# A change to a kernel

A Trainium2 kernel in Tile for eight cores. Each change is traced through the code before it is run; then its result is given, and at the end why.

## The inputs

From the reference program:

~~~python
kernel_name = 'mk_conv_seq_d1_conv_nchw192_cba063'
_drawn_inputs = setup_float32
def setup_float32(seed: int = 0):
    np.random.seed(seed)
    _w = jnp.asarray
    def _rec_inputs():
        import jax
        import jax.numpy as jnp
        _gk = jax.random.key(0)
        x = 7.572e-06 + 1 * jax.random.normal(jax.random.fold_in(_gk, 1), (16, 192, 56, 56), jnp.float32)
        return x
    x = _rec_inputs()
    def _L0_conv_setup():
        import jax, jax.numpy as jnp
        import numpy as np
        DIM = 192
        WIN = 7
        HEADS = 6
        SHIFT = 3
        HID = 4 * DIM
        def _ln(x, w, b, eps=1e-05):
            m = jnp.mean(x, axis=-1, keepdims=True)
            v = jnp.var(x, axis=-1, keepdims=True)
            return (x - m) * jax.lax.rsqrt(v + eps) * w + b
        key = jax.random.key(0)
        ks = jax.random.split(key, 8)
        B, C, H, W = (16, DIM, 56, 56)
        s = lambda k, shape, fan: jax.random.normal(k, shape, jnp.float32) * (1.0 / np.sqrt(fan))
        return {'x': jax.random.normal(ks[0], (B, C, H, W), jnp.float32), 'norm1_w': jnp.ones((C,), jnp.float32), 'norm1_b': jnp.zeros((C,), jnp.float32), 'qkv_w': s(ks[1], (3 * C, C), C), 'qkv_b': jnp.zeros((3 * C,), jnp.float32), 'proj_w': s(ks[2], (C, C), C), 'proj_b': jnp.zeros((C,), jnp.float32), 'norm2_w': jnp.ones((C,), jnp.float32), 'norm2_b': jnp.zeros((C,), jnp.float32), 'fc1_w': s(ks[3], (HID, C), C), 'fc1_b': jnp.zeros((HID,), jnp.float32), 'fc2_w': s(ks[4], (C, HID), HID), 'fc2_b': jnp.zeros((C,), jnp.float32)}
    _L0_conv_all = _L0_conv_setup()
    _L0_conv_in = {k: v for k, v in _L0_conv_all.items() if k in ('norm1_w', 'norm1_b', 'qkv_w', 'qkv_b', 'proj_w', 'proj_b', 'norm2_w', 'norm2_b', 'fc1_w', 'fc1_b', 'fc2_w', 'fc2_b', )}
    del _L0_conv_all
    return {
        "x": x,
        "L0_conv_norm1_w": _L0_conv_in["norm1_w"],
        "L0_conv_norm1_b": _L0_conv_in["norm1_b"],
        "L0_conv_qkv_w": _L0_conv_in["qkv_w"],
        "L0_conv_qkv_b": _L0_conv_in["qkv_b"],
        "L0_conv_proj_w": _L0_conv_in["proj_w"],
        "L0_conv_proj_b": _L0_conv_in["proj_b"],
        "L0_conv_norm2_w": _L0_conv_in["norm2_w"],
        "L0_conv_norm2_b": _L0_conv_in["norm2_b"],
        "L0_conv_fc1_w": _L0_conv_in["fc1_w"],
        "L0_conv_fc1_b": _L0_conv_in["fc1_b"],
        "L0_conv_fc2_w": _L0_conv_in["fc2_w"],
        "L0_conv_fc2_b": _L0_conv_in["fc2_b"],
    }
def setup_float32(seed=0):
    import zlib
    import numpy as np
    out = dict(_drawn_inputs(seed))
    spreads = {'L0_conv_norm1_w': (1.0, 0.2),
     'L0_conv_norm1_b': (0.0, 0.1),
     'L0_conv_qkv_b': (0.0, 0.1),
     'L0_conv_proj_b': (0.0, 0.1),
     'L0_conv_norm2_w': (1.0, 0.2),
     'L0_conv_norm2_b': (0.0, 0.1),
     'L0_conv_fc1_b': (0.0, 0.1),
     'L0_conv_fc2_b': (0.0, 0.1)}
    factors = {}
    for name, (base, spread) in spreads.items():
        noise = np.random.default_rng([zlib.crc32(name.encode()), seed]).standard_normal(out[name].shape)
        drawn = base * np.exp(spread * noise) if base else spread * noise
        out[name] = jnp.asarray(drawn.astype(out[name].dtype))
    for name, factor in factors.items():
        out[name] = (out[name] * factor).astype(out[name].dtype)
    return out
def setup_inputs():
    return {k: jnp.asarray(v).astype(jnp.bfloat16) for k, v in setup_float32(0).items()}
~~~

## The kernel

This version passes the check below. Parts that the changes do not touch are left out, as marked.

~~~python
from concourse import mybir
from concourse.libnrt import PhysicalAddress, get_dma_mask_from_physical, logical_to_physical_core_id
from concourse.masks import make_identity
ACT = mybir.ActivationFunctionType
ALU = mybir.AluOpType
ET = mybir.EngineType
BF = mybir.dt.bfloat16
F32 = mybir.dt.float32
AX = mybir.AxisListType
C, HID, NU, T, WT = 192, 768, 8, 392, 49
ROWS = [0, 7, 1, 2, 3, 4, 5, 6]
EPS = 1e-5
TINY = 2.0**-62
SAFE = 2.0**34
def input_shard_spec():
    return {"x": (("core_a", "core_b", "hbm"), None, None, None)}
def kernel(tc, ins, outs):
    nc = tc.nc
    out = outs[0]
    sizes = [3] * (NU - 1) + [1] * 3
    recv = [nc.dram_tensor(f"recv{k}", [8, 128, n * T], BF, kind="Internal") for k, n in enumerate(sizes)]
    redo = [nc.dram_tensor(f"redo{u}", [8, 128, 3 * T], BF, kind="Internal") for u in range(NU)]
# ... lines 23 to 25 left out
    ):
        votes = cpool.tile([128, 8, 8], BF, name="votes")
        with tc.collective(
            replica_groups=[list(range(8))],
            shared_outs=[votes[:]] + [r[:, :, :] for r in recv + redo],
            sems=len(sizes) + 2,
        ) as tcc:
            Kernel(tc, ins, out, recv, redo, votes, tcc, cpool, work).run()
class Kernel:
    def __init__(self, tc, ins, out, recv, redo, votes, tcc, cpool, work):
        self.tc, self.nc, self.out, self.recv, self.tcc = tc, tc.nc, out, recv, tcc
        self.ins = {k.replace("L0_conv_", ""): v for k, v in ins.items()}
        self.cpool, self.work, self.redo, self.votes, self.slow = cpool, work, redo, votes, False
    def const(self, shape, dt, name):
        return self.cpool.tile(shape, dt, name=name)
    def pieces(self, u):
        w = ROWS[u]
        return [(0, 7 * w + 3, 7)] if w < 7 else [(0, 52, 4), (4, 0, 3)]
    def load_x(self, u):
        nc, x = self.nc, self.ins["x"]
        t = self.const([128, 3, T], BF, f"x{u}")
        pieces = self.pieces(u)
        for d, r0, n in pieces:
# ... lines 49 to 52 left out
            for b in range(2):
                (nc.scalar if u == 0 and b == 0 else nc.sync).dma_start(
                    out=t[64 * b : 64 * b + 64, 2, d * 56 : (d + n) * 56],
                    in_=x[b, 128:192, r0 : r0 + n, :].rearrange("c h w -> c (h w)"),
                )
        self.x[u] = t
    def row(self, name, n, q):
        t = self.const([1, n], BF, f"{name}_row")
        q.dma_start(out=t[:], in_=self.ins[name][:].rearrange("(o c) -> o c", o=1))
        return t
    def rowbc(self, name, q):
        t = self.const([128, C], BF, f"{name}_bc")
        v = self.ins[name]
        q.dma_start(out=t[:], in_=v[:].rearrange("(o c) -> o c", o=1).broadcast_to([128, C]))
        return t
    def column(self, dst, row, lo, n, start=True):
        self.nc.tensor.matmul(dst, lhsT=row[0:1, lo : lo + n], rhs=self.ones[0:1, 0:1], start=start, stop=True)
    def consts(self):
        nc = self.nc
        self.ones = self.const([128, 128], BF, "ones")
        nc.gpsimd.memset(self.ones[:], 1.0)
        self.eps = self.const([128, 1], F32, "eps")
        nc.gpsimd.memset(self.eps[:], EPS)
        self.tiny = self.const([128, 1], F32, "tiny")
        nc.gpsimd.memset(self.tiny[:], TINY)
        self.guard = [self.const([128, 3, T], BF, f"guard{i}") for i in range(2)]
        for t in self.guard:
            nc.gpsimd.memset(t[:], 0.0)
        self.ident = self.const([128, 128], BF, "ident")
        make_identity(nc, self.ident[:])
        self.oh = []
        for b in range(2):
            z = self.const([128, 128], BF, f"oh{b}")
            nc.gpsimd.memset(z[:], 0.0)
            nc.gpsimd.memset(z[:, 64 * b : 64 * b + 64], 1.0)
            self.oh.append(z)
        self.obd = self.const([128, 128], BF, "obd")
        nc.gpsimd.memset(self.obd[:], 0.0)
        for b in range(2):
            nc.gpsimd.memset(self.obd[64 * b : 64 * b + 64, 64 * b : 64 * b + 64], 1.0)
    def consts2(self):
        nc = self.nc
        self.cen = []
        for i, n in enumerate((128, 64)):
            e = self.const([128, 256], F32, f"cen{i}")
            nc.gpsimd.memset(e[:], -1.0 / C)
            self.cen.append(e)
        g = nc.gpsimd
        g.tensor_tensor(self.cen[0][:, 0:128], self.cen[0][:, 0:128], self.ident[:], ALU.add)
        for k in (128, 192):
            g.tensor_tensor(self.cen[1][0:64, k : k + 64], self.cen[1][0:64, k : k + 64], self.ident[0:64, 0:64], ALU.add)
        self.wqA = self.const([128, 576], BF, "wqA")
        self.wqR = [self.const([128, 576], BF, f"wqR{b}") for b in range(2)]
        nc.gpsimd.memset(self.wqR[0][64:128, :], 0.0)
        nc.gpsimd.memset(self.wqR[1][0:64, :], 0.0)
        self.xnbuf = []
        for i in range(2):
            pair = self.const([128, 16, 64], BF, f"xnA{i}"), self.const([128, 8, 64], BF, f"xnR{i}")
            for t in pair:
                nc.gpsimd.memset(t[:, :, WT:64], 0.0)
            self.xnbuf.append(pair)
    def consts3(self):
        nc = self.nc
        self.wpRA = [self.const([128, 128], BF, f"wpRA{b}") for b in range(2)]
        self.wpAR = [self.const([128, 128], BF, f"wpAR{b}") for b in range(2)]
        self.wpRR = self.const([128, 128], BF, "wpRR")
        for t in (*self.wpRA, *self.wpAR, self.wpRR):
            nc.gpsimd.memset(t[:], 0.0)
        self.w1A = self.const([128, HID], BF, "w1A")
        self.w1R = self.const([128, HID], BF, "w1R")
    def loads(self):
        nc, ins = self.nc, self.ins
        wq = ins["qkv_w"]
        A, S = nc.scalar, nc.sync
        r = [self.const([128, C], BF, f"wq_raw{i}") for i in range(3)]
        rv = self.const([96, 2, C], BF, "wv_raw")
        self.load_x(0)
        A.dma_start(out=r[0][:], in_=wq[0:128, :])
        self.n1w = self.row("norm1_w", C, A)
        A.dma_start(out=r[1][:], in_=wq[192:320, :])
        A.dma_start(out=r[2][0:64, :], in_=wq[128:192, :])
        S.dma_start(out=r[2][64:128, :], in_=wq[320:384, :])
        S.dma_start(out=rv[:], in_=wq[384:576, :].rearrange("(t p) c -> p t c", p=96))
        self.n1b = self.row("norm1_b", C, S)
        self.bq_row = self.row("qkv_b", 576, S)
        self.wq_raw, self.wv_raw = r, rv
        self.load_x(1)
        self.wp_raw = self.const([96, 2, C], BF, "wp_raw")
        S.dma_start(out=self.wp_raw[:], in_=ins["proj_w"][:, :].rearrange("(t p) c -> p t c", p=96))
        self.pb_row = self.row("proj_b", C, S)
        self.w1_raw = self.const([128, 6, C], BF, "w1_raw")
        S.dma_start(out=self.w1_raw[:], in_=ins["fc1_w"][:, :].rearrange("(t p) c -> p t c", p=128))
        self.n2w, self.n2b = self.row("norm2_w", C, S), self.rowbc("norm2_b", S)
        self.b1_row = self.row("fc1_b", HID, S)
        self.load_x(2)
        self.w2_raw = self.const([96, 2, HID], BF, "w2_raw")
        S.dma_start(out=self.w2_raw[:], in_=ins["fc2_w"][:, :].rearrange("(t p) c -> p t c", p=96))
        self.b2_row = self.row("fc2_b", C, S)
        for u in range(3, NU):
            self.load_x(u)
    def flip(self, psA, psR, w, n):
        idn = self.ident[0:n, 0:n]
        self.nc.tensor.matmul(psA, lhsT=w[:, 0:128], rhs=idn, start=True, stop=True)
        for b in range(2):
            self.nc.tensor.matmul(
                psR[64 * b : 64 * b + 64], lhsT=w[:, 128:C], rhs=idn, start=True, stop=True, tile_position=(0, 64 * b)
            )
    def prep_qkv_a(self):
        nc, V = self.nc, self.nc.vector
        self.wT = [self.const([128, 576], BF, f"wT{i}") for i in range(2)]
        cols = self.dense()
# ... lines 164 to 174 left out
        A, R = self.dense(), self.dense()
# ... lines 176 to 179 left out
        A = self.dense()
# ... lines 181 to 184 left out
    def prep_qkv_w(self, o):
        nc, V, wT, cw = self.nc, self.nc.vector, self.wT, self.cw
        n = o.stop - o.start
        A, R = self.dense(), self.dense()
        for ps, cs in ((A, slice(0, 128)), (R, slice(128, 256))):
            nc.tensor.matmul(ps[:, 0:n], lhsT=cw[0][:, cs], rhs=wT[0][:, o], start=True, stop=False)
            nc.tensor.matmul(ps[:, 0:n], lhsT=cw[1][0:64, cs], rhs=wT[1][0:64, o], start=False, stop=True)
        nc.scalar.copy(self.wqA[:, o], A[:, 0:n])
        V.tensor_copy(self.wqR[0][0:64, o], R[0:64, 0:n])
        nc.scalar.copy(self.wqR[1][64:128, o], R[64:128, 0:n])
    def prep_qkv_b(self):
        nc, V, wT = self.nc, self.nc.vector, self.wT
# ... lines 197 to 215 left out
    def prep_proj(self):
        nc, work, V, ident = self.nc, self.work, self.nc.vector, self.ident
        self.wpc = []
        for ct in range(2):
            ps = self.dense()
            for i in range(2):
                src, o = self.wp_raw[:, i, :], slice(96 * i, 96 * i + 96)
                for p, cs in (((0, slice(0, 128)),), ((0, slice(128, C)), (64, slice(128, C))))[ct]:
                    m = cs.stop - cs.start
                    nc.tensor.matmul(
                        ps[p : p + m, o], lhsT=src[:, cs], rhs=ident[0:96, 0:96], start=True, stop=True,
                        tile_position=(0, p),
                    )
            s = work.tile([128, 1], F32, name="pp_s")
            V.tensor_reduce(s[:], ps[:, 0:C], AX.X, ALU.add)
            V.tensor_scalar(s[:], s[:], -1.0 / C, None, ALU.mult)
            w = self.const([128, C], BF, f"wpc{ct}")
            V.tensor_scalar(w[:], ps[:, 0:C], s[:], None, ALU.add)
            self.wpc.append(w)
        wA, wR = self.wpc
        for b in range(2):
            h = slice(64 * b, 64 * b + 64)
            nc.gpsimd.tensor_copy(self.wpRA[b][h, :], wR[h, 0:128])
            nc.gpsimd.tensor_copy(self.wpAR[b][:, h], wA[:, 128:C])
            nc.gpsimd.tensor_copy(self.wpRR[h, h], wR[h, 128:C])
    def prep_proj_b0(self):
        nc, V, ident = self.nc, self.nc.vector, self.ident
        bv = self.const([96, 2], BF, "bv")
        for i in range(2):
            V.tensor_copy(bv[:, i : i + 1], self.bq[3 + i][0:96, :])
        wraw = self.const([96, 2, C], BF, "wpT96")
        for ct in range(2):
            ps = self.dense()
            for i in range(2):
                nc.tensor.matmul(
                    ps[0:96, 96 * i : 96 * i + 96], lhsT=self.wp_raw[:, i, 96 * ct : 96 * ct + 96],
                    rhs=ident[0:96, 0:96], start=True, stop=True,
                )
            nc.scalar.copy(wraw[:, ct, :], ps[0:96, 0:C])
        self.bv, self.wraw = bv, wraw
    def prep_proj_b1(self):
        nc, V, bv, wraw = self.nc, self.nc.vector, self.bv, self.wraw
        bvp = self.dense()
        for j, (lo, n, parts) in enumerate(((0, 128, (0,)), (128, 64, (0, 64)))):
            for p in parts:
# ... lines 261 to 263 left out
                nc.tensor.matmul(
                    dst, lhsT=self.pb_row[0:1, lo : lo + n], rhs=self.ones[0:1, 0:1], start=False, stop=True
                )
        full = self.const([128, 2], F32, "pb_full")
# ... lines 268 to 271 left out
    def prep_proj_b2(self):
        nc, work, V = self.nc, self.work, self.nc.vector
        full, fullb = self.pb_full
        ps = self.dense()
        nc.tensor.matmul(ps[:, 0:1], lhsT=self.ones[:, :], rhs=fullb[:, 0:1], start=True, stop=False)
        nc.tensor.matmul(ps[:, 0:1], lhsT=self.ones[0:64, :], rhs=fullb[0:64, 1:2], start=False, stop=True)
        mean = work.tile([128, 1], F32, name="pp_mean")
        V.tensor_scalar(mean[:], ps[:, 0:1], -1.0 / C, None, ALU.mult)
        pb = self.const([128, 2], F32, "pb")
        V.tensor_scalar(pb[:], full[:], mean[:], None, ALU.add)
        self.pb = [pb[:, 0:1], pb[:, 1:2]]
    def prep_fc1_b(self):
        nc, work, V = self.nc, self.work, self.nc.vector
        self.b1 = self.const([128, 6], F32, "b1")
        self.b1_dot = self.const([128, 6], F32, "b1_dot")
        ps = self.dense()
        self.column(ps[:, 0:1], self.n2w, 0, 128)
        for p in (0, 64):
            self.column(ps[p : p + 64, 1:2], self.n2w, 128, 64)
        self.n2w_cols = self.const([128, 2], F32, "n2w_cols")
        V.tensor_copy(self.n2w_cols[:], ps[:, 0:2])
        for t in range(6):
            junk = work.tile([128, C], F32, name="prep_junk")
            V.scalar_tensor_tensor(
                junk[:], self.w1_raw[:, t, :], 1.0, self.n2b[:], ALU.mult, ALU.mult,
                accum_out=self.b1_dot[:, t : t + 1],
            )
    def prep_fc1(self, j):
        nc, work, V = self.nc, self.work, self.nc.vector
        ps = self.dense()
        for i in range(2):
            k = slice(128 * i, 128 * i + 128)
            self.flip(ps[:, k], ps[:, 256 + 128 * i : 384 + 128 * i], self.w1_raw[:, 2 * j + i, :], 128)
        o = slice(256 * j, 256 * j + 256)
        nc.scalar.activation(self.w1A[:, o], ps[:, 0:256], ACT.Identity, scale=self.n2w_cols[:, 0:1])
        nc.scalar.activation(self.w1R[:, o], ps[:, 256:512], ACT.Identity, scale=self.n2w_cols[:, 1:2])
        if j == 2:
            ps = self.dense()
            for t in range(6):
                self.column(ps[:, t : t + 1], self.b1_row, 128 * t, 128)
            V.tensor_tensor(self.b1[:], self.b1_dot[:], ps[:, 0:6], ALU.add)
    def prep_fc2(self, j):
        nc, V, ident = self.nc, self.nc.vector, self.ident
        if j == 0:
            self.w2A = self.const([128, 6, 128], BF, "w2A")
            self.w2R = self.const([128, 6, 64], BF, "w2R")
        ps = self.dense()
        for k in range(2):
            o = slice(128 * (2 * j + k), 128 * (2 * j + k) + 128)
            for i in range(2):
                nc.tensor.matmul(
                    ps[:, C * k + 96 * i : C * k + 96 * i + 96], lhsT=self.w2_raw[:, i, o], rhs=ident[0:96, 0:96],
                    start=True, stop=True,
                )
        p = ps[:, 0 : 2 * C].rearrange("p (k o) -> p k o", k=2)
        V.tensor_copy(self.w2A[:, 2 * j : 2 * j + 2, :], p[:, :, 0:128])
        V.tensor_copy(self.w2R[:, 2 * j : 2 * j + 2, :], p[:, :, 128:C])
        if j == 2:
            ps = self.dense()
            self.column(ps[:, 0:1], self.b2_row, 0, 128)
            for q in (0, 64):
                self.column(ps[q : q + 64, 1:2], self.b2_row, 128, 64)
            b2 = self.const([128, 2], F32, "b2")
            V.tensor_copy(b2[:], ps[:, 0:2])
            self.b2 = [b2[:, 0:1], b2[:, 1:2]]
    def exp_set(self):
        self.nc.scalar.preload_act_table_set("natural_log_exp_and_others")
    def dense(self):
        return self.pd.tile([128, 512], F32, name="dense")
    def big(self):
        return self.pbig.tile([128, 2, 512], F32, name="big")
    def a_sq(self, u):
        x = self.x[u]
        q = self.work.tile([128, 3, T], BF, name="xsq")
        e = self.nc.vector if u == 0 else self.nc.gpsimd
        e.tensor_tensor(q[:], x[:], x[:], ALU.mult)
        for b in range(2):
            h = slice(64 * b, 64 * b + 64)
            e.tensor_tensor(q[h, b, :], q[h, b, :], q[h, 2, :], ALU.add)
        self.xsq[u] = q
    def sums(self, src, n=3):
        ps = self.dense()
        for i, w in enumerate((self.oh[0], self.oh[1], self.obd)[:n]):
            self.nc.tensor.matmul(ps[:, 0:T], lhsT=w[:], rhs=src[:, i, :], start=i == 0, stop=i == n - 1)
        return ps
    def a_stat(self, u):
        self.st[u] = self.sums(self.x[u]), self.sums(self.xsq[u], 2)
    def a_ln(self, u, part):
        nc, work = self.nc, self.work
        if part == 0:
            s1, s2 = self.st[u]
            msq = work.tile([128, T], F32, name="msq")
            nc.scalar.activation(msq[:], s1[:, 0:T], ACT.Square, scale=float(C) ** -0.5)
            var = work.tile([128, T], F32, name="var")
            nc.vector.tensor_tensor(var[:], s2[:, 0:T], msq[:], ALU.subtract)
            self.ln[u] = var
        elif part == 1:
            ln = work.tile([128, T], F32, name="ln")
            nc.scalar.activation(ln[:], self.ln[u][:], ACT.Ln, bias=self.eps[:], scale=1.0 / C)
            self.ln[u] = ln
        else:
            rstd = work.tile([128, T], BF, name="rstd")
            nc.scalar.activation(rstd[:], self.ln[u][:], ACT.Exp, scale=-0.5)
            self.ln[u] = rstd
    def a_xn(self, u):
        nc, x, rstd = self.nc, self.x[u], self.ln[u]
        xa, xr = self.xnbuf[u % 2]
        lo, hi = slice(0, 64), slice(64, 128)
        blocks = [
            (xa[lo, 0:8, 0:WT], x[lo, 0, :], rstd[lo, :]),
            (xa[hi, 0:8, 0:WT], x[hi, 0, :], rstd[lo, :]),
            (xa[lo, 8:16, 0:WT], x[lo, 1, :], rstd[hi, :]),
            (xa[hi, 8:16, 0:WT], x[hi, 1, :], rstd[hi, :]),
            (xr[:, :, 0:WT], x[:, 2, :], rstd[:, :]),
        ]
        for i, (dst, src, rs) in enumerate(blocks):
            d = dst.rearrange("p w (r c) -> p w r c", c=7)
            s = src.rearrange("p (r w) -> p r w", r=7)
            k = rs.rearrange("p (r w) -> p r w", r=7)
            sm = s[:, :, 3:52].rearrange("p r (w c) -> p w r c", c=7)
            km = k[:, :, 3:52].rearrange("p r (w c) -> p w r c", c=7)
            nc.vector.tensor_tensor(d[:, 0:7, :, :], sm, km, ALU.mult)
            e = nc.vector if i in (1, 2) else nc.gpsimd
            e.tensor_tensor(d[:, 7, :, 0:4], s[:, :, 52:56], k[:, :, 52:56], ALU.mult)
            e.tensor_tensor(d[:, 7, :, 4:7], s[:, :, 0:3], k[:, :, 0:3], ALU.mult)
    def mm3(self, ps, wA, wR, srcA, srcR):
        nc = self.nc
        nc.tensor.matmul(ps, lhsT=wA, rhs=srcA, start=True, stop=False)
        nc.tensor.matmul(ps, lhsT=wR, rhs=srcR, start=False, stop=True)
    def a_qk(self, u, i):
        nc, work, V = self.nc, self.work, self.nc.vector
        xa, xr = self.xnbuf[u % 2]
        dst = work.tile([128, 2 * T + 16], BF, name=("q03", "k03", "qk45")[i])
        if i == 1 or self.slow:
            nc.gpsimd.memset(dst[:, 2 * T :], 0.0)
        o = slice(128 * i, 128 * i + 128)
        for b in range(2):
            ps = self.dense()
            self.mm3(ps[:, 0:T], self.wqA[:, o], self.wqR[b][:, o], xa[:, 8 * b : 8 * b + 8, 0:WT], xr[:, :, 0:WT])
            t = slice(b * T, (b + 1) * T)
            if i == 0:
                nc.scalar.activation(dst[:, t], ps[:, 0:T], ACT.Identity, bias=self.bq[i])
            else:
                V.tensor_scalar(dst[:, t], ps[:, 0:T], self.bq[i], None, ALU.add)
        if i == 2:
            k4 = work.tile([64, 2 * T + 16], BF, name="k45")
            nc.gpsimd.memset(k4[:, 2 * T :], 0.0)
            V.tensor_copy(k4[:, 0 : 2 * T], dst[64:128, 0 : 2 * T])
            self.qk[u, 3] = k4
        self.qk[u, i] = dst
    def a_v(self, u, pp):
        nc = self.nc
        xa, xr = self.xnbuf[u % 2]
        if pp == 0:
            self.v[u] = self.work.tile([128, 8, C], BF, name="v")
        v = self.v[u]
        ps = self.dense()
        for j in range(2):
            b, pr = divmod(2 * pp + j, 4)
            for w, src, st, w0 in ((self.wqA, xa, True, 8 * b + 2 * pr), (self.wqR[b], xr, False, 2 * pr)):
                nc.tensor.matmul(
                    ps[:, j * C : (j + 1) * C],
# ... lines 434 to 437 left out
    def b_scores(self, u):
        self.pt[u] = self.work.tile([128, 6, 8, WT], BF, name="pt")
    def b_s(self, u, ch):
        nc = self.nc
        q, k, q4, k4 = (self.qk[u, i] for i in range(4))
        s = self.big()
        for bp in range(8):
            for par in range(2):
                for hh in range(2):
                    h = 2 * ch + hh
                    Q, K, r = (q, k, 32 * h) if h < 4 else (q4, k4, 32 * (h - 4))
                    t0 = (2 * bp + par) * WT
                    nc.tensor.matmul(
                        s[64 * par : 64 * par + 64, hh, bp * WT : (bp + 1) * WT],
                        lhsT=K[r : r + 32, t0 : t0 + 64],
                        rhs=Q[r : r + 32, t0 : t0 + WT],
                        start=True, stop=True,
                        tile_position=(r, 64 * par),
                    )
        self.s[u, ch] = s
    def b_exp(self, u, ch):
        s = self.s[u, ch]
        self.nc.scalar.activation(
            self.pt[u][:, 2 * ch : 2 * ch + 2, :, :].rearrange("p h w t -> p h (w t)"),
            s[:, :, 0 : 8 * WT], ACT.Exp, scale=32.0**-0.5,
        )
    def b_av(self, u, slot):
        nc, v, pt = self.nc, self.v[u], self.pt[u]
        od = self.big()
        if slot < 2:
            cols = [(slot, h) for h in range(4)]
        else:
            cols = [(b, h) for b in range(2) for h in (4, 5)]
        for pr in range(4):
            for par in range(2):
                K = slice(64 * par, 64 * par + WT)
                for j, (b, h) in enumerate(cols):
                    nc.tensor.matmul(
                        od[32 * j : 32 * j + 32, par, pr * WT : (pr + 1) * WT],
                        lhsT=v[K, 4 * b + pr, 32 * h : 32 * h + 32],
                        rhs=pt[K, h, 4 * b + pr, :],
                        start=True, stop=True, tile_position=(64 * par, 32 * j),
                    )
        for par in range(2):
            K = slice(64 * par, 64 * par + WT)
            for j, (b, h) in enumerate(cols):
                nc.tensor.matmul(
                    od[32 * j : 32 * j + 32, par, 4 * WT : 8 * WT],
                    lhsT=self.ones[K, 0:32],
                    rhs=pt[K, h, 4 * b : 4 * b + 4, :].rearrange("p w t -> p (w t)"),
                    start=True, stop=True, tile_position=(64 * par, 32 * j),
                )
        self.od[u, slot] = od
    def b_norm(self, u, slot):
        nc, od, work = self.nc, self.od[u, slot], self.work
        ln = work.tile([128, 2, 4 * WT], F32, name="lnD")
        nc.scalar.activation(ln[:], od[:, :, 4 * WT : 8 * WT], ACT.Ln, bias=self.tiny[:])
        if slot == 0:
            self.rd[u] = work.tile([128, 3, 2, 4 * WT], BF, name="rD")
        r = self.rd[u][:, slot, :, :]
        nc.scalar.activation(r, ln[:], ACT.Exp, scale=-1.0)
        o = work.tile([128, T], BF, name=f"o{slot}")
        nc.vector.tensor_tensor(
            o[:].rearrange("p (w a t) -> p a w t", a=2, t=WT),
            od[:, :, 0 : 4 * WT].rearrange("p a (w t) -> p a w t", t=WT),
            r.rearrange("p a (w t) -> p a w t", t=WT),
            ALU.mult,
        )
        self.o[u, slot] = o
    def b_proj(self, u, s):
        nc, work = self.nc, self.work
        o0, o1, oR = (self.o[u, k] for k in range(3))
        if s == 0:
            self.y[u] = work.tile([128, 3, T], BF, name="y"), work.tile([128, 3, T], BF, name="ysq")
        y, ysq = self.y[u]
        ps = self.dense()
        if s < 2:
            self.mm3(ps[:, 0:T], self.wpc[0][:, 0:128], self.wpRA[s][:], (o0, o1)[s][:], oR[:])
        else:
            nc.tensor.matmul(ps[:, 0:T], lhsT=self.wpAR[0][:], rhs=o0[:], start=True, stop=False)
            nc.tensor.matmul(ps[:, 0:T], lhsT=self.wpAR[1][:], rhs=o1[:], start=False, stop=False)
            nc.tensor.matmul(ps[:, 0:T], lhsT=self.wpRR[:], rhs=oR[:], start=False, stop=True)
        nc.vector.tensor_scalar(y[:, s, :], ps[:, 0:T], self.pb[s // 2], None, ALU.add)
        e = nc.vector if u == NU - 1 else nc.gpsimd
        e.tensor_tensor(ysq[:, s, :], y[:, s, :], y[:, s, :], ALU.mult)
    def b_ln2(self, u, part):
        nc, work = self.nc, self.work
        if part == 0:
            self.rstd[u] = self.sums(self.y[u][1])
        elif part == 1:
            ln = work.tile([128, T], F32, name="ln2")
            nc.scalar.activation(ln[:], self.rstd[u][:, 0:T], ACT.Ln, bias=self.eps[:], scale=1.0 / C)
            self.rstd[u] = ln
        else:
            rstd = work.tile([128, T], BF, name="rstd2")
            nc.scalar.activation(rstd[:], self.rstd[u][:], ACT.Exp, scale=-0.5)
            self.rstd[u] = rstd
    def b_yn(self, u):
        nc = self.nc
        y, rstd = self.y[u][0], self.rstd[u]
        yn = self.work.tile([128, 3, T], BF, name="yn")
        lo, hi = slice(0, 64), slice(64, 128)
        blocks = [(lo, 0, lo), (hi, 0, lo), (lo, 1, hi), (hi, 1, hi), (slice(0, 128), 2, slice(0, 128))]
        for i, (p, sl, pr) in enumerate(blocks):
            d = yn[p, sl, :].rearrange("p (r w) -> p r w", r=7)
            s = y[p, sl, :].rearrange("p (w r c) -> p w r c", w=8, c=7)
            k = rstd[pr, :].rearrange("p (w r c) -> p w r c", w=8, c=7)
            dm = d[:, :, 3:52].rearrange("p r (w c) -> p w r c", c=7)
            e = nc.vector if i in (1, 2) or u == NU - 1 and i < 4 else nc.gpsimd
            e.tensor_tensor(dm, s[:, 0:7, :, :], k[:, 0:7, :, :], ALU.mult)
            e.tensor_tensor(d[:, :, 52:56], s[:, 7, :, 0:4], k[:, 7, :, 0:4], ALU.mult)
            e.tensor_tensor(d[:, :, 0:3], s[:, 7, :, 4:7], k[:, 7, :, 4:7], ALU.mult)
        self.yn[u] = yn
    def c_fc1(self, u, j):
        nc, yn = self.nc, self.yn[u]
        if j == 0:
            self.h[u] = self.work.tile([128, 6, 2, T], BF, name="h")
        h = self.h[u]
        ps = {t: self.big() for t in (2 * j, 2 * j + 1)}
        for part in range(2):
            for t, p in ps.items():
                o = slice(128 * t, 128 * t + 128)
                for b in range(2):
                    k = slice(0, 128) if part == 0 else slice(64 * b, 64 * b + 64)
                    nc.tensor.matmul(
                        p[:, b, 0:T], lhsT=(self.w1A, self.w1R)[part][k, o], rhs=yn[k, (b, 2)[part], :],
                        start=part == 0, stop=part == 1, tile_position=(k.start, 0),
                    )
        for t, p in ps.items():
            nc.scalar.activation(h[:, t, :, :], p[:, :, 0:T], ACT.Gelu, bias=self.b1[:, t : t + 1])
    def c_fc1_last(self, u, b, j):
        nc, yn = self.nc, self.yn[u]
        if j == 0 and b == 0:
            self.h[u] = self.work.tile([128, 6, 2, T], BF, name="h")
        h = self.h[u]
        ps = self.big()
        for part in range(2):
            k = slice(0, 128) if part == 0 else slice(64 * b, 64 * b + 64)
            for i in range(2):
                o = slice(128 * (2 * j + i), 128 * (2 * j + i) + 128)
                nc.tensor.matmul(
                    ps[:, i, 0:T], lhsT=(self.w1A, self.w1R)[part][k, o], rhs=yn[k, (b, 2)[part], :],
                    start=part == 0, stop=part == 1, tile_position=(k.start, 0),
                )
# ... lines 582 to 584 left out
    def c_fc2(self, u, s):
        nc, h, x = self.nc, self.h[u], self.x[u]
        last = u == NU - 1 and not self.slow
        if last:
            ot = self.work.tile([128, 1, T], BF, name=f"ot{s}")
            self.ot[u, s] = ot
        else:
            if s == 0:
                self.ot[u] = self.work.tile([128, 3, T], BF, name="ot")
            ot = self.ot[u]
        ps = self.dense()
        for t in range(6):
            if s < 2:
                nc.tensor.matmul(ps[:, 0:T], lhsT=self.w2A[:, t, :], rhs=h[:, t, s, :], start=t == 0, stop=t == 5)
            else:
                for b in range(2):
                    nc.tensor.matmul(
                        ps[64 * b : 64 * b + 64, 0:T], lhsT=self.w2R[:, t, :], rhs=h[:, t, b, :],
                        start=t == 0, stop=t == 5, tile_position=(0, 64 * b),
                    )
        nc.vector.scalar_tensor_tensor(ot[:, 0 if last else s, :], ps[:, 0:T], self.b2[s // 2], x[:, s, :], ALU.add, ALU.add)
    def store_own(self, u, own, slots):
        nc = self.nc
        o = self.out.rearrange("(r b) c h w -> b r c (h w)", b=2)
        for d, r0, n in self.pieces(u):
            cols, px = slice(d * 56, (d + n) * 56), slice(r0 * 56, (r0 + n) * 56)
            if len(slots) == 3:
                nc.sync.dma_start(out=o[:, 0, 0:128, px].rearrange("b c f -> c b f"), in_=own[:, 0:2, cols])
            for i, s in enumerate(slots):
                if s < 2 and len(slots) < 3:
                    nc.sync.dma_start(out=o[s, 0, 0:128, px], in_=own[:, i, cols])
                elif s == 2:
                    for b in range(2):
                        nc.sync.dma_start(out=o[b, 0, 128:192, px], in_=own[64 * b : 64 * b + 64, i, cols])
    def store_others(self, u, recv, slots):
# ... lines 620 to 622 left out
        for d, r0, n in self.pieces(u):
            cols, px = slice(d * 56, (d + n) * 56), slice(r0 * 56, (r0 + n) * 56)
            for i, s in enumerate(slots):
                if s < 2:
                    nc.sync.dma_start(out=o[s, 1:8, 0:128, px], in_=others[i, 1:8, :, cols])
                else:
                    for b in range(2):
                        nc.sync.dma_start(
                            out=o[b, 1:8, 128:192, px], in_=others[i, 1:8, 64 * b : 64 * b + 64, cols]
                        )
    def arms(self):
        for arm in self.tc.SwitchCoreId([ET.Pool, ET.SP], n=128):
            rank = arm.logical % 8
            base = arm.logical - rank
            dst = logical_to_physical_core_id(base)
            total = 0
            for r in range(1, 8):
                total += bin(get_dma_mask_from_physical(logical_to_physical_core_id(base + r), dst)).count("1")
            yield arm, rank, dst, total
    def transfer(self, arm, dst, out_ap, ot, sem):
        pa = PhysicalAddress.from_phys(dst, node_id=arm.node_id_4)
        self.tcc.remote_dma(
            out_ap, ot.rearrange("p s t -> p (s t)"), remote_sem=sem, pid=pa.pnc, routing_id=pa.rid,
            dma_engine_mask=get_dma_mask_from_physical(arm.pa.phys, dst),
        )
    def send(self, u, slot=None):
        tcc = self.tcc
        if slot is None:
            ot, k, slots = self.ot[u], u, (0, 1, 2)
        else:
            ot, k, slots = self.ot[u, slot], NU - 1 + slot, (slot,)
        recv, sem = self.recv[k], tcc.sems[k]
        for arm, rank, dst, total in self.arms():
            if rank == 0:
                tcc.wait_entry_barrier(synchronizes=[recv[:, :, :]])
                tcc.wait_inc(sem, total, acquire=[recv[:, :, :]])
                self.store_own(u, ot[:], slots)
                self.store_others(u, recv[:, :, :], slots)
            else:
                self.transfer(arm, dst, recv[rank], ot[:], sem)
    def watch(self, u):
        V = self.nc.vector
        pt = self.pt[u][:].rearrange("p h w t -> p h (w t)")
        top = self.work.tile([128, 3, T], BF, name="guard_pt")
        V.tensor_tensor(top[:], pt[:, 0:3, :], pt[:, 3:6, :], ALU.max)
        for acc, new in zip(self.guard, (top[:], self.rd[u][:].rearrange("p s a t -> p s (a t)"))):
            V.tensor_tensor(acc[:], acc[:], new, ALU.max)
    def vote(self):
        nc, V, tcc = self.nc, self.nc.vector, self.tcc
        top = self.const([128, 1], F32, "guard_top")
        V.tensor_tensor(self.guard[0][:], self.guard[0][:], self.guard[1][:], ALU.max)
        V.tensor_reduce(top[:], self.guard[0][:], AX.XY, ALU.max)
        ok = self.const([128, 8], BF, "guard_ok")
        V.tensor_scalar(ok[:], top[:].broadcast_to([128, 8]), SAFE, None, ALU.is_le)
        sem = tcc.sems[len(self.recv)]
        inc = tcc.remote_dma_broadcast_einops(self.votes[:], ok[:], remote_sem=sem, repeat="R p f -> S p R f")
        tcc.wait_inc(sem, inc, acquire=[self.votes[:]])
    def tally(self):
        nc, V = self.nc, self.nc.vector
        good = self.const([128, 1], F32, "good")
        V.tensor_reduce(good[:], self.votes[:], AX.XY, ALU.add)
        goodb = self.const([128, 1], BF, "goodb")
        V.tensor_copy(goodb[:], good[:])
        ps = self.dense()
        nc.tensor.matmul(ps[0:1, 0:1], lhsT=self.ones[:, 0:1], rhs=goodb[:], start=True, stop=True)
        bad = self.const([1, 1], mybir.dt.int32, "bad")
        V.tensor_scalar(bad[:], ps[0:1, 0:1], 64.0 * 128, None, ALU.is_lt)
        return nc.values_load(bad[0:1, 0:1], min_val=0, max_val=1)
    def recompute(self):
        tcc = self.tcc
        self.slow = True
        sem = tcc.sems[len(self.recv) + 1]
        for u in range(NU):
            self.exp_set()
            self.a_sq(u)
            self.a_stat(u)
            for part in range(3):
                self.a_ln(u, part)
            self.a_xn(u)
            for i in range(3):
                self.a_qk(u, i)
            for i in range(4):
                self.a_v(u, i)
            self.b_scores(u)
            for ch in range(3):
                self.b_max_softmax(u, ch)
            for sl in range(3):
                self.b_av(u, sl)
                self.b_norm(u, sl)
            for sl in range(3):
                self.b_proj(u, sl)
# ... lines 714 to 718 left out
            for sl in range(3):
                self.c_fc2(u, sl)
            ot = self.ot[u]
            for arm, rank, dst, total in self.arms():
                if rank == 0:
                    tcc.wait_entry_barrier(synchronizes=[self.redo[u][:, :, :]])
                    self.store_own(u, ot[:], (0, 1, 2))
                else:
                    self.transfer(arm, dst, self.redo[u][rank], ot[:], sem)
        for arm, rank, dst, total in self.arms():
            if rank == 0:
                tcc.wait_inc(sem, NU * total, acquire=[r[:, :, :] for r in self.redo])
                for u in range(NU):
                    self.store_others(u, self.redo[u][:, :, :], (0, 1, 2))
    def b_max_softmax(self, u, ch):
        nc, V, work = self.nc, self.nc.vector, self.work
        q, k, q4, k4 = (self.qk[u, i] for i in range(4))
        scale = 32.0**-0.5
        s = self.big()
        for bp in range(8):
            for par in range(2):
                for hh in range(2):
                    h = 2 * ch + hh
                    Q, K, r = (q, k, 32 * h) if h < 4 else (q4, k4, 32 * (h - 4))
                    t0 = (2 * bp + par) * WT
                    nc.tensor.matmul(
# ... lines 745 to 748 left out
        top = work.tile([128, 2, 8], F32, name="rowmax")
        V.tensor_reduce(top[:], s[:, :, 0 : 8 * WT].rearrange("p h (w t) -> p h w t", t=WT), AX.X, ALU.max)
        V.tensor_scalar(top[:], top[:], -scale, None, ALU.mult)
        p = work.tile([128, 2, 8, WT], BF, name="prob")
        for hh in range(2):
            for bp in range(8):
                nc.scalar.activation(
                    p[:, hh, bp, :], s[:, hh, bp * WT : (bp + 1) * WT], ACT.Exp, bias=top[:, hh, bp : bp + 1], scale=scale
                )
        t = self.big()
        for par in range(2):
            K = slice(64 * par, 64 * par + WT)
            for hh in range(2):
                for bp in range(8):
                    nc.tensor.matmul(
                        t[K, hh, bp * WT : (bp + 1) * WT], lhsT=p[K, hh, bp, :], rhs=self.ident[K, K],
                        start=True, stop=True, tile_position=(64 * par, 64 * par),
                    )
        for par in range(2):
            K = slice(64 * par, 64 * par + WT)
            V.tensor_copy(
                self.pt[u][K, 2 * ch : 2 * ch + 2, :, :].rearrange("p h w t -> p h (w t)"), t[K, :, 0 : 8 * WT]
            )
    def run(self):
        tc = self.tc
        for n in ("x", "xsq", "st", "ln", "s", "rstd", "qk", "v", "pt", "rd", "od", "o", "y", "yn", "h", "ot"):
            setattr(self, n, {})
        with (
            tc.psum_pool(name="pd", bufs=4) as self.pd,
            tc.psum_pool(name="pb", bufs=2) as self.pbig,
            tc.manual_schedule(engines={ET.PE, ET.Activation, ET.DVE, ET.Pool, ET.SP}),
        ):
            self.exp_set()
            self.loads()
            self.consts()
            self.a_sq(0)
            self.consts2()
            self.a_stat(0)
            for part in range(3):
                self.a_ln(0, part)
            self.prep_qkv_a()
            self.a_xn(0)
            self.a_sq(1)
            self.consts3()
            self.prep_qkv_w(slice(0, 384))
            self.prep_qkv_b()
            self.prep_qkv_w(slice(384, 576))
            self.a_qk(0, 0)
            self.prep_proj()
            self.a_qk(0, 1)
            self.a_stat(1)
            self.a_ln(1, 0)
            self.prep_proj_b0()
            self.a_qk(0, 2)
            self.a_ln(1, 1)
            self.a_ln(1, 2)
            self.prep_proj_b1()
            self.start_scores(0)
            for pp in range(4):
                self.a_v(0, pp)
            self.a_xn(1)
            self.prep_proj_b2()
            self.a_sq(2)
            for s in range(NU):
                self.step(s)
            with tc.If(self.tally()):
                self.recompute()
    def step(self, s):
        L, A, M, F = s + 2 < NU, s + 1 < NU, 0 <= s - 1, 0 <= s - 2
        l, a, b, m, f = s + 2, s + 1, s, s - 1, s - 2
        def fc1(j):
            if M:
                self.c_fc1(m, j)
            else:
                self.prep_fc1(j)
        def fill(i):
            if F:
                sl = (0, 2, 1)[i]
                self.c_fc2(f, sl)
                if sl == 1:
                    self.send(f)
            else:
                qk(i)
        def ln1(part):
            if L:
                self.a_ln(l, part)
        def av(sl):
            self.b_av(b, sl)
            self.b_norm(b, sl)
        def qk(i):
            if A:
                self.a_qk(a, i)
        def v(i):
            if A:
                self.a_v(a, i)
        if s:
            self.exp_set()
        if s:
            fill(0)
            self.watch(m)
            self.start_scores(b)
        else:
            self.prep_fc1_b()
            fill(0)
        if M:
            self.b_ln2(m, 0)
            self.b_ln2(m, 1)
        if L:
            self.a_stat(l)
        ln1(0)
        self.b_s(b, 2)
        self.b_exp(b, 2)
        if M:
            self.b_ln2(m, 2)
            self.b_yn(m)
        if s + 3 < NU:
            self.a_sq(s + 3)
        av(0)
        fill(1)
        ln1(1)
        av(1)
        fill(2)
        ln1(2)
        av(2)
        if F:
            for i in range(3):
                qk(i)
        else:
            v(0)
            v(1)
        if F:
            v(0)
        fc1(0)
        if F:
            v(1)
        v(2)
        self.b_proj(b, 0)
        if s == 1:
            self.prep_fc2(0)
        fc1(1)
        v(3)
        self.b_proj(b, 1)
        self.b_proj(b, 2)
        if s == 1:
            self.prep_fc2(1)
            self.prep_fc2(2)
        if L:
            self.a_xn(l)
        fc1(2)
        if not A:
            self.finish(b)
    def start_scores(self, b):
        self.b_scores(b)
        for ch in range(2):
            self.b_s(b, ch)
            self.b_exp(b, ch)
    def finish(self, b):
        m = b - 1
        self.exp_set()
        for part in range(3):
            self.b_ln2(b, part)
        self.b_yn(b)
        self.c_fc2(m, 0)
        self.c_fc2(m, 2)
        self.c_fc2(m, 1)
        self.send(m)
        self.watch(b)
        self.vote()
        for im in range(2):
            for j in range(3):
                self.c_fc1_last(b, im, j)
            if im == 0:
                self.c_fc2(b, 0)
                self.send(b, 0)
        for sl in (2, 1):
            self.c_fc2(b, sl)
            self.send(b, sl)
~~~

## The check

Each version is built for the chip and then run in the instruction-level simulator with its race detector on. The run must end, and the outputs must be finite and agree with the reference within bounds. A version can fail by a data race, a semaphore race, a deadlock, NaN or inf, wrong values, a read of memory that it has not written, or a refusal by the build. The simulator fills memory that was never written with NaN and refuses most reads of bytes that still belong to an earlier tile. Tile gives a tile its slot at its first write; tiles of one tag take their slots in the order in which the code first writes them, while other ready work may be reordered; a deadlock over slots is found when the kernel is built.

## Change 1, to the kernel above

~~~diff
--- before.py
+++ after.py
@@ -80,12 +80,6 @@
             nc.gpsimd.memset(t[:], 0.0)
         self.ident = self.const([128, 128], BF, "ident")
         make_identity(nc, self.ident[:])
-        self.oh = []
-        for b in range(2):
-            z = self.const([128, 128], BF, f"oh{b}")
-            nc.gpsimd.memset(z[:], 0.0)
-            nc.gpsimd.memset(z[:, 64 * b : 64 * b + 64], 1.0)
-            self.oh.append(z)
         self.obd = self.const([128, 128], BF, "obd")
         nc.gpsimd.memset(self.obd[:], 0.0)
         for b in range(2):
@@ -336,26 +330,36 @@
             self.b2 = [b2[:, 0:1], b2[:, 1:2]]
     def exp_set(self):
         self.nc.scalar.preload_act_table_set("natural_log_exp_and_others")
+    def gelu_set(self):
+        self.nc.scalar.preload_act_table_set("gelu_and_others")
     def dense(self):
         return self.pd.tile([128, 512], F32, name="dense")
     def big(self):
         return self.pbig.tile([128, 2, 512], F32, name="big")
+    def fold(self, dst, src, b):
+        self.nc.vector.tensor_tensor(dst[64 * b : 64 * b + 64, :], src[0:64, :], src[64:128, :], ALU.add)
     def a_sq(self, u):
         x = self.x[u]
         q = self.work.tile([128, 3, T], BF, name="xsq")
         e = self.nc.vector if u == 0 else self.nc.gpsimd
         e.tensor_tensor(q[:], x[:], x[:], ALU.mult)
-        for b in range(2):
-            h = slice(64 * b, 64 * b + 64)
-            e.tensor_tensor(q[h, b, :], q[h, b, :], q[h, 2, :], ALU.add)
         self.xsq[u] = q
-    def sums(self, src, n=3):
+    def a_fold(self, u):
+        V = self.nc.vector
+        self.xf[u] = []
+        for t, name in ((self.x[u], "xf"), (self.xsq[u], "xsqf")):
+            f = self.work.tile([128, T], BF, name=name)
+            for b in range(2):
+                self.fold(f, t[:, b, :], b)
+            V.tensor_tensor(f[:], f[:], t[:, 2, :], ALU.add)
+            self.xf[u].append(f)
+    def sums(self, src):
         ps = self.dense()
-        for i, w in enumerate((self.oh[0], self.oh[1], self.obd)[:n]):
-            self.nc.tensor.matmul(ps[:, 0:T], lhsT=w[:], rhs=src[:, i, :], start=i == 0, stop=i == n - 1)
+        for i, t in enumerate(src):
+            self.nc.tensor.matmul(ps[:, 0:T], lhsT=self.obd[:], rhs=t, start=i == 0, stop=i == len(src) - 1)
         return ps
     def a_stat(self, u):
-        self.st[u] = self.sums(self.x[u]), self.sums(self.xsq[u], 2)
+        self.st[u] = [self.sums([f[:]]) for f in self.xf[u]]
     def a_ln(self, u, part):
         nc, work = self.nc, self.work
         if part == 0:
@@ -508,8 +512,9 @@
         nc, work = self.nc, self.work
         o0, o1, oR = (self.o[u, k] for k in range(3))
         if s == 0:
-            self.y[u] = work.tile([128, 3, T], BF, name="y"), work.tile([128, 3, T], BF, name="ysq")
-        y, ysq = self.y[u]
+            self.y[u] = [work.tile([128, n, T], BF, name=t) for t, n in (("y", 3), ("ysq", 3))]
+            self.y[u].append(work.tile([128, T], BF, name="ysqf"))
+        y, ysq, yf = self.y[u]
         ps = self.dense()
         if s < 2:
             self.mm3(ps[:, 0:T], self.wpc[0][:, 0:128], self.wpRA[s][:], (o0, o1)[s][:], oR[:])
@@ -520,10 +525,13 @@
         nc.vector.tensor_scalar(y[:, s, :], ps[:, 0:T], self.pb[s // 2], None, ALU.add)
         e = nc.vector if u == NU - 1 else nc.gpsimd
         e.tensor_tensor(ysq[:, s, :], y[:, s, :], y[:, s, :], ALU.mult)
+        if s < 2:
+            self.fold(yf, ysq[:, s, :], s)
     def b_ln2(self, u, part):
         nc, work = self.nc, self.work
         if part == 0:
-            self.rstd[u] = self.sums(self.y[u][1])
+            ysq, yf = self.y[u][1:]
+            self.rstd[u] = self.sums([yf[:], ysq[:, 2, :]])
         elif part == 1:
             ln = work.tile([128, T], F32, name="ln2")
             nc.scalar.activation(ln[:], self.rstd[u][:, 0:T], ACT.Ln, bias=self.eps[:], scale=1.0 / C)
@@ -661,7 +669,7 @@
             else:
                 self.transfer(arm, dst, recv[rank], ot[:], sem)
     def watch(self, u):
-        V = self.nc.vector
+        V = self.nc.gpsimd if u < NU - 1 else self.nc.vector
         pt = self.pt[u][:].rearrange("p h w t -> p h (w t)")
         top = self.work.tile([128, 3, T], BF, name="guard_pt")
         V.tensor_tensor(top[:], pt[:, 0:3, :], pt[:, 3:6, :], ALU.max)
@@ -695,6 +703,7 @@
         for u in range(NU):
             self.exp_set()
             self.a_sq(u)
+            self.a_fold(u)
             self.a_stat(u)
             for part in range(3):
                 self.a_ln(u, part)
@@ -771,7 +780,7 @@
             )
     def run(self):
         tc = self.tc
-        for n in ("x", "xsq", "st", "ln", "s", "rstd", "qk", "v", "pt", "rd", "od", "o", "y", "yn", "h", "ot"):
+        for n in ("x", "xsq", "xf", "st", "ln", "s", "rstd", "qk", "v", "pt", "rd", "od", "o", "y", "yn", "h", "ot"):
             setattr(self, n, {})
         with (
             tc.psum_pool(name="pd", bufs=4) as self.pd,
@@ -782,6 +791,7 @@
             self.loads()
             self.consts()
             self.a_sq(0)
+            self.a_fold(0)
             self.consts2()
             self.a_stat(0)
             for part in range(3):
@@ -796,6 +806,7 @@
             self.a_qk(0, 0)
             self.prep_proj()
             self.a_qk(0, 1)
+            self.a_fold(1)
             self.a_stat(1)
             self.a_ln(1, 0)
             self.prep_proj_b0()
@@ -809,6 +820,9 @@
             self.a_xn(1)
             self.prep_proj_b2()
             self.a_sq(2)
+            self.a_fold(2)
+            self.a_stat(2)
+            self.a_ln(2, 0)
             for s in range(NU):
                 self.step(s)
             with tc.If(self.tally()):
@@ -845,7 +859,8 @@
             self.exp_set()
         if s:
             fill(0)
-            self.watch(m)
+            if s + 3 < NU:
+                self.a_fold(s + 3)
             self.start_scores(b)
         else:
             self.prep_fc1_b()
@@ -853,16 +868,15 @@
         if M:
             self.b_ln2(m, 0)
             self.b_ln2(m, 1)
-        if L:
-            self.a_stat(l)
-        ln1(0)
         self.b_s(b, 2)
         self.b_exp(b, 2)
         if M:
             self.b_ln2(m, 2)
             self.b_yn(m)
-        if s + 3 < NU:
-            self.a_sq(s + 3)
+        if s == 0:
+            self.a_sq(3)
+        if s + 4 < NU:
+            self.a_sq(s + 4)
         av(0)
         fill(1)
         ln1(1)
@@ -878,6 +892,8 @@
             v(1)
         if F:
             v(0)
+        if A:
+            self.watch(b)
         fc1(0)
         if F:
             v(1)
@@ -894,6 +910,11 @@
             self.prep_fc2(2)
         if L:
             self.a_xn(l)
+        if s == 0:
+            self.a_fold(3)
+        if s + 3 < NU:
+            self.a_stat(s + 3)
+            self.a_ln(s + 3, 0)
         fc1(2)
         if not A:
             self.finish(b)
~~~

### Trace

**1. Hunks in order.**
- `consts`: `oh0`, `oh1` and their four Pool memsets go; `obd` stays.
- `gelu_set` is added; `fold` is a DVE add of two 64-partition halves.
- `a_sq`: the two in-place adds into `q[h, b, :]` go.
- `a_fold`: new work tags `xf` and `xsqf`, [128, 392] bf16.
- `sums` takes a list of 2-D operands, all against `obd`; `a_stat` makes two dense tiles of one matmul each.
- `b_proj`: third tile `ysqf`, folded for s = 0 and 1; `b_ln2` sums `yf` and `ysq[:, 2, :]`.
- `watch` moves to Pool for u < 7.
- `recompute`, `run`, `step`: `a_fold` calls; `a_stat` and `a_ln(.., 0)` move to an earlier step; `a_sq` runs one unit earlier; `watch(b)` replaces `watch(m)`.

**2. Removed names.** Among printed lines, `self.oh` was read only in `sums`, which now reads `obd`. `obd` is zeroed and given two 64x64 blocks of ones in `consts()`, before `a_stat(0)`. `gelu_set` is never called. `xf` is added to the names `run` initialises to dictionaries. `self.y[u]` becomes a list of three; `b_yn` takes `[0]`, `b_ln2` takes `[1:]` and `b_proj` unpacks all three. The readers fit.

**3. Do the sums keep their value?** Slot b of x holds channels 0 to 127 of image b, and slot 2 holds channels 128 to 191 with image b on partitions 64b to 64b+63. For b = 0 the fold writes f[0:64] from `src[0:64]` plus `src[64:128]`; for b = 1 it writes f[64:128]. Then `f + t[:, 2, :]` adds the remaining channels in the same partition half. `obd` sums each half of 64 and returns it to all 64 output rows. That is the 192-channel total, on the rows where `oh` and `obd` put it. Each `sums([f[:]])` has start and stop both true on its own bank.

For `ysq`, s = 0 fills `yf[0:64]`, s = 1 fills `yf[64:128]`, and slot 2 joins as the second accumulated matmul: start true then false, stop false then true. All 128 partitions of `yf` are written before the read.

**4. Precision.** The folds round to bf16, once or twice per value. Those of squares are positive, with relative error near 2^-9 averaged over 64 terms. `s1` feeds only `msq`, a small correction to variance for near-zero-mean data; the centred weights remove the mean elsewhere. The error stays far below bf16 output noise. These are elementwise adds, not reductions with a low-precision accumulator.

**5. Is `fold` a legal instruction?** Its SBUF inputs start at partitions 0 and 64. The Trainium skill's VectorE page says that such a pair can hang a later Vector instruction, and that the compiler back end refuses a `tensor_tensor` with differing starts. The accepted kernel already issues this form: `a_xn` block 1 multiplies `x[hi, 0, :]` by `rstd[lo, :]` with `nc.vector.tensor_tensor`, starts 64 and 0, and block 2 uses 0 and 64. So this check's build does not refuse the form. For the hang, Tile makes later DVE instructions that can hang wait; the exceptions, a critical section and a staggered loop, are not where `fold` sits. Inside the `If`, `recompute` already calls `a_xn`. Closed, with the unseen back-end check as a small residual.

**6. The `xsq` schedule.** Before the loop: sq 0, fold 0, sq 1, fold 1, sq 2, fold 2. Step 0: sq 3, sq 4, and fold 3 only near the end. Step 1: fold 4, sq 5. Step 3: fold 6, sq 7. Step 4: fold 7, no sq. Every fold follows its square.

Are two live tiles too many? Units 3 and 4 coexist in step 0. The `work` pool's slot count is in the left-out kernel lines. Printed evidence: in step 1, F is false, so `fill(0)` calls `a_qk(2, 0)` and writes `q03` for unit 2 before `start_scores(1)` reads `q03` of unit 1. Two `q03` tiles thus overlap in the passing order, and no `work.tile` call carries its own count. Two slots are strongly suggested. With two, sq 3 takes unit 1's slot (released by fold 1), sq 4 takes unit 2's (fold 2), and sq 5 takes unit 3's (fold 3, end of step 0). No wait points forward.

**7. Statistics timing.** `ln1(1)` in step 0 needs `ln[2]` as `var`: `a_ln(2, 0)` now runs before the loop. Step 0's end makes unit 3 for step 1; step 3's makes unit 6 for step 4; step 4's makes unit 7 for step 5. Step 5 makes none, as s + 3 = 8. `var(s+2)` was consumed by `ln1(1)` before `var(s+3)` is written, and `a_xn(l)` reads key l, not s + 3. `xf` of unit s+3 is consumed by `a_stat(s+3)` before the next fold.

**8. PSUM.** Dense has four one-bank slots and big has two two-bank slots: eight banks. The moved `a_stat` takes two dense tiles and `a_ln(.., 0)` directly after releases both: ACT reads `s1`, DVE reads `s2` and `msq`. Neither read needs anything issued later. `fc1(2)` uses big tiles for m ≥ 0, and `prep_fc1(2)` in step 0 uses dense tiles in turn.

**9. Engine cycles.** DVE's fold of `ysq` waits on Pool's square, which waits on DVE's preceding `y` write. Pool has `watch(b)` ahead of that square; it needs `pt` and all three `rd` slots, from `b_exp` and `b_norm`, which do not wait on `b_proj`. Pool's `b_yn(m)` and `a_sq` parts precede it with older inputs. No cycle appears.

**10. `watch` coverage and operands.** Units 0 to 6 run in their own step after `av(2)`, so `rd[b]` is complete; unit 7 runs in `finish` on DVE before `vote`. The operands are SBUF bf16, so the ban on Pool touching PSUM is not met, and `max` is elementwise. `pt` rows 49 to 63 are written because `b_s` uses 64 K columns. The guard hand-over from Pool to DVE gets a Tile semaphore. Successive Pool maxima use matching partitions, hence the same Q7 core.

**11. ACT tables.** `Square` now falls between Gelu calls. The Trainium skill's ScalarE page says that a back-end pass places a load before each activation needing one, so the value holds.

**12. Space.** Three 784-byte tags, each padded to 800, at two slots add 4800 bytes, less 512 for `oh`. Printed work tags come to roughly 57 KB per slot and constants to about 65 KB, near 180 KB at two slots, below about 208 KiB.

**13. Forecast.** No certain fault was found. The riskiest new access is `a_sq(4)` while `xsq` of unit 3 is live, closed by `self.a_fold(2)` before the loop given two slots. Next is `fold`'s split start partitions, closed by Tile's added wait. A deadlock over slots is the residual. The change is expected to pass.

Verdict before the run: it passes the check (chance of passing: 86 in 100).

### Result

The version was refused by the build.

~~~text
AssertionError: tensor_tensor on nc.gpsimd: max with in0 dt.bfloat16, in1 dt.bfloat16 and out dt.bfloat16 has no Pool-engine datapath: with a floating-point out the Pool engine runs only pow, or add, subtract and mult on floating-point inputs (neuron-cc: NCC_IBIR766 "the Pool engine only supports pow/add/subtract/mult for float TensorTensor", or NCC_IXCG966 / NCC_IXCG083 when in0 is a 32- or 64-bit integer); use nc.vector.tensor_tensor
~~~

## Trying a fix

The message refuses a `tensor_tensor` on `nc.gpsimd` that takes `max` of two bf16 inputs into a bf16 output: with a floating-point output the Pool engine runs only pow, add, subtract and mult. The change set `V = self.nc.gpsimd if u < NU - 1 else self.nc.vector` in `watch`. The first such call is `watch(0)` in step 0, whose `V.tensor_tensor(top[:], pt[:, 0:3, :], pt[:, 3:6, :], ALU.max)` has three bf16 operands; both maxima into `guard` have the same form. The other printed Pool `tensor_tensor` calls are mult or add. A repair can supply an engine that has the operation. All three maxima share `V`, so its one assignment is the place. The new position of `watch(b)` is not at fault and stays, as do the folds and the earlier squares and statistics.

~~~diff
--- before.py
+++ after.py
@@ -670,5 +670,5 @@
                 self.transfer(arm, dst, recv[rank], ot[:], sem)
     def watch(self, u):
-        V = self.nc.gpsimd if u < NU - 1 else self.nc.vector
+        V = self.nc.vector
         pt = self.pt[u][:].rearrange("p h w t -> p h (w t)")
         top = self.work.tile([128, 3, T], BF, name="guard_pt")
~~~

Every `max` then runs on DVE, as in the passing kernel, so this refusal goes. At its new place `watch(b)` waits only for `b_exp` and the three `b_norm` results, all issued earlier, so DVE's fixed order gains no cycle, and no tile is added. The refusal may have hidden a later fault: the three new work tags against SBUF space, the slots of `xsq`, or the rounding of the folds. The counts traced for these leave moderate risk. Chance of passing: 87 in 100.

The patched version passed the check.

The run confirms that the refusal is gone and that no second fault stood behind it in this check; the patched version was not run on a chip. The patch cures the fault and gives up only the move of `watch` to Pool; its new place stays. "Waits only for `b_exp` and the three `b_norm` results" is too narrow: `watch(0)` also needs the Pool memsets of `guard` in `consts`, likewise issued earlier.

## Why change 1 failed

The deciding rule comes from the build's message: an engine has its own list of floating-point `tensor_tensor` operations, and Pool's list lacks the maximum. Before the change `V = self.nc.vector` kept every unit's guard on an engine that has it. The floating-point dtypes are part of the rule, since the message limits Pool to those operations for a floating-point output. The placement of the calls and the memory of their operands had no part in the refusal.

On a chip. The build refuses this version, so no program exists and nothing reaches a chip.

The trace in hindsight. Step 10 went wrong: "the ban on Pool touching PSUM is not met, and `max` is elementwise". It checked memory, dtype and core mapping, and assumed that any elementwise operation exists on Pool. Step 1 had already noted that `watch` moves to Pool, but no step compared the operation with that engine's list. Step 13's forecast that the change would pass rests on the same omission.

The printed code gave a warning: floating-point `tensor_tensor` calls on Pool use only `ALU.add` and `ALU.mult` (`consts2`, `a_sq`, `a_xn`, `b_proj`, `b_yn`), while `ALU.max` appeared only on `nc.vector`. That is a hint; the rule itself is in the message. The Trainium skill's GPSIMD page lists elementwise add, mul and max as work for VectorE because Pool is about twice as slow for two inputs, which reads as legal but slow. For a floating-point max the message disagrees, and it decides here.

The conclusions of steps 6 and 12 hold: the patched version keeps the order of squares and folds and the three new tags, and it was built and passed. The two-slot count remains an inference from the printed lines.

To carry over. When a change moves a floating-point `tensor_tensor` from `nc.vector` to `nc.gpsimd`, check its ALU operation against what Pool runs (pow, add, subtract, mult), besides dtype and memory; `max` is refused.
